# A change to a kernel

A Trainium2 kernel in Tile. Each change is traced through the code before it is run; then its result is given, and at the end why.

## The inputs

From the reference program:

~~~python
kernel_name = 'mk_seq_preln_d2_jaxref_r8_5db1d4'
~~~

The reference program's inputs, by name, type and shape:

~~~text
L0_attn_x: float32 [4, 512, 256]
L0_attn_Wq: float32 [256, 256]
L0_attn_bq: float32 [256]
L0_attn_Wkv: float32 [32, 256]
L0_attn_bkv: float32 [32]
L0_ffn_gate_w: float32 [2, 256]
L0_ffn_w_gate: float32 [2, 1024, 256]
L0_ffn_w_up: float32 [2, 1024, 256]
L0_ffn_w_down: float32 [2, 256, 1024]
L1_attn_W_xproj: float32 [48, 256]
L1_attn_W_dt: float32 [256, 32]
L1_attn_b_dt: float32 [256]
L1_attn_A_log: float32 [256, 8]
L1_attn_D_param: float32 [256]
L1_ffn_gate_w: float32 [64, 256]
L1_ffn_w_gate: float32 [64, 256, 176]
L1_ffn_w_up: float32 [64, 256, 176]
L1_ffn_w_down: float32 [64, 176, 256]
L1_ffn_sh_gate: float32 [352, 256]
L1_ffn_sh_up: float32 [352, 256]
L1_ffn_sh_down: float32 [256, 352]
~~~

## The kernel

This version passes the check below. Parts that the changes do not touch are left out, as marked.

~~~python
from contextlib import ExitStack, contextmanager
import concourse.bass as bass
import concourse.tile as tile
from concourse import mybir
from concourse._compat import with_exitstack
from concourse.masks import make_identity, make_upper_triangular
F32 = mybir.dt.float32
I32 = mybir.dt.int32
U32 = mybir.dt.uint32
BF16 = mybir.dt.bfloat16
AF = mybir.ActivationFunctionType
ALU = mybir.AluOpType
AX = mybir.AxisListType
P = 128
NB, L, D = 4, 512, 256
NJ = L // P
T = NB * L
H, HD = 16, 16
QKV = H * HD + 2 * HD
E0, FF = 2, 1024
NF = FF // P
NT0 = NJ + E0 - 1
NEAR = (2, 0, 0, 0)
RW0 = D + 2
NOBODY = 4096
NS, DTR = 8, 32
NBC = 2 * NS
NX = 2 * DTR
E1, F1, TOPK, CAP = 64, 176, 6, 64
FH = F1 // 2
FSH = 2 * F1
SH_CHUNKS = [(0, 128), (128, 128), (256, 96)]
XR = D + E1
TURNS = 30
EARLY = 24
AHEAD = 5
BEGUN = 1
PART = NB - 1
T2 = 2 * L
TP = PART * L
TL = T - T2
LEAD = 6
EPS = 1e-5
TINY = 2.0**-126
def _together(*gens):
    gens = [(g, n) for g, n in gens if n]
    done = [0] * len(gens)
    while any(d < n for d, (_, n) in zip(done, gens)):
        i = min(range(len(gens)), key=lambda k: (done[k] + 1) / gens[k][1] if done[k] < gens[k][1] else 9e9)
        gens[i][0][done[i]]()
        done[i] += 1
def _all(steps):
    try:
        while True:
            next(steps)
    except StopIteration as end:
        return end.value
def _each(steps):
    return lambda: next(steps, None)
@contextmanager
def _in_turn(tc):
    order = mybir.DependencyInfo(mybir.DependencyClass.NoSync, mybir.DependencyReason.DATA)
    traced = tc.nc.cur_bb.bb.instructions
    first = len(traced)
    yield
    last = {}
    for i in traced[first:]:
        if i.engine == mybir.EngineType.SP:
            continue
        if i.engine in last:
            tc.add_manual_dep(i, last[i.engine], order, reason="in turn")
        last[i.engine] = i.name
# ... lines 73 to 98 left out
):
    nc = tc.nc
    x_rows = x_in.rearrange("b (j p) d -> b p j d", p=P)
    const = ctx.enter_context(tc.tile_pool(name="const", bufs=1))
    keep = ctx.enter_context(tc.tile_pool(name="keep", bufs=1))
    dram = ctx.enter_context(tc.tile_pool(name="dram", bufs=1, space=bass.MemoryType.DRAM))
    xrow = dram.tile([T, XR], F32, name="xrow")
    ytabs = [dram.tile([2 * TP + P, D], F32, name=f"ytab{i}") for i in range(2)]
    ylast = dram.tile([2 * TL + P, D], F32, name="ylast")
    by_expert = [dram.tile([NT0 * P, RW0], F32, name=f"by_expert{b}") for b in range(NB)]
    back = [dram.tile([L, D], F32, name=f"back{b}") for b in range(NB)]
    xs = [keep.tile([P, NJ, D], F32, name=f"x{b}") for b in range(NB)]
    for b in range(2):
        nc.sync.dma_start(xs[b], x_rows[b])
    wqkv = const.tile([P, 2, QKV], F32, name="wqkv")
    nc.scalar.dma_start(wqkv[:, :, 0 : H * HD], wq_t.rearrange("(c p) o -> p c o", p=P))
    nc.scalar.dma_start(wqkv[:, :, H * HD : QKV], wkv_t.rearrange("(c p) o -> p c o", p=P))
    bias = const.tile([P, QKV], F32, name="bias")
    nc.scalar.dma_start(bias[:, 0 : H * HD], bq.partition_broadcast(P))
    nc.scalar.dma_start(bias[:, H * HD : QKV], bkv.partition_broadcast(P))
    gate0 = const.tile([P, 2, E0], F32, name="gate0")
    gate1 = const.tile([P, 2, E1], F32, name="gate1")
    wx = const.tile([P, 2, NX], F32, name="wx")
    wdt = const.tile([NX, D], F32, name="wdt")
    bdt = const.tile([P, 2], F32, name="bdt")
    dpar = const.tile([P, 2], F32, name="dpar")
    aneg = const.tile([P, 2, NS], F32, name="aneg")
    shg = const.tile([P, 2, FSH], F32, name="shg")
    shu = const.tile([P, 2, FSH], F32, name="shu")
    shd = const.tile([P, 3, D], F32, name="shd")
    ident = const.tile([P, P], F32, name="ident")
    make_identity(nc, ident)
    tri = const.tile([P, P], F32, name="tri")
    make_upper_triangular(nc, tri, 1.0, diag=False)
    all_ones = const.tile([P, P], F32, name="all_ones")
    nc.vector.memset(all_ones, 1.0)
    blank = const.tile([P, RW0], F32, name="blank")
    nc.vector.memset(blank, 0.0)
    nc.vector.memset(blank[:, D + 1 : RW0].bitcast(U32), NOBODY)
    token_i = const.tile([P, NJ], I32, name="token_i")
    nc.gpsimd.iota(token_i, pattern=[[P, NJ]], base=0, channel_multiplier=1)
    token = const.tile([P, NJ], F32, name="token")
    nc.vector.tensor_copy(token, token_i)
    tile_i = const.tile([P, NT0], I32, name="tile_i")
    nc.gpsimd.iota(tile_i, pattern=[[1, NT0]], base=0, channel_multiplier=0)
    tile_no = const.tile([P, NT0], F32, name="tile_no")
    nc.vector.tensor_copy(tile_no, tile_i)
    tile_at = const.tile([P, NJ], F32, name="tile_at")
    nc.vector.tensor_scalar_mul(tile_at, tile_no[:, 0:NJ], float(P))
    NK = 96
    nc.gpsimd.memset(wx[:, :, NBC:DTR], 0.0)
    sel = const.tile([NK, NBC, P], BF16, name="sel")
# ... lines 151 to 154 left out
    parts = const.tile([NK, L], BF16, name="parts")
    nc.gpsimd.memset(parts, 0.0)
    ones = const.tile([P, 1], F32, name="ones")
    nc.vector.memset(ones, 1.0)
    ends = const.tile([P, 2], F32, name="ends")
    nc.vector.memset(ends[:, 0:1], -1.0)
    nc.vector.memset(ends[:, 1:2], -2.0)
    eps = const.tile([P, 1], F32, name="eps")
    nc.vector.memset(eps, EPS)
    zero_row = blank[:, 0:D]
    rank = const.tile([P, L], F32, name="rank")
    behind_of = const.tile([P, 3], F32, name="behind_of")
# ... lines 167 to 169 left out
    iota_p = const.tile([P, 1], I32, name="iota_p")
    nc.gpsimd.iota(iota_p, pattern=[[0, 1]], base=0, channel_multiplier=1)
    odd = const.tile([P, 2], F32, name="odd")
    nc.vector.memset(odd, 0.0)
    spare = const.tile([P, 2], F32, name="spare")
# ... lines 175 to 177 left out
    lists01 = keep.tile([64, 2, CAP], F32, name="lists01")
    lists = keep.tile([64, 5, CAP], F32, name="lists")
    perm = keep.tile([64, E1], F32, name="perm")
    order = keep.tile([1, E1], I32, name="order")
    early = keep.tile([64, 1], F32, name="early")
    scores_t = keep.tile([64, 2, L], F32, name="scores_t")
    earlier = const.tile([64, E1], F32, name="earlier")
    same = const.tile([64, E1], F32, name="same")
# ... lines 186 to 198 left out
    second_of = const.tile([64, 1], F32, name="second_of")
# ... lines 200 to 202 left out
    number = const.tile([64, 1], F32, name="number")
    nc.vector.tensor_copy(number, iota_p[0:64, :])
    whole = const.tile([64, 2], F32, name="whole")
    nc.vector.memset(whole, 0.5)
    behind_done = const.tile([P, E1 // 2], F32, name="behind_done")
    nc.vector.memset(behind_done[:, 0:EARLY], float(T2))
    nc.vector.memset(behind_done[:, EARLY:], float(TP))
    masks = keep.tile([P, NJ, 2, E1], F32, name="masks")
    slot_tok = [keep.tile([P, E1 // 2], U32, name=f"slot_tok{i}") for i in range(3)]
    slot_row = [keep.tile([P, E1 // 2], U32, name=f"slot_row{i}") for i in range(3)]
    def moe_weights(g, pool):
        wgu = pool.tile([P, 2, 2, 2, F1], F32, tag="wgu", name=f"wgu{g}")
        wd = pool.tile([FH, 2, 2, D], F32, tag="wd", name=f"wd{g}")
        with tc.issue_after(chain["weights"].ins) if chain.get("weights") else ExitStack():
            e = nc.sync.value_load(order[0:1, 2 * g : 2 * g + 1], min_val=0, max_val=E1 - 2)
        pair = bass.ds(e, 2)
        nc.sync.dma_start(wgu[:, :, 0, :, :], wg1[pair].rearrange("e (p c) f -> p e c f", c=2))
        nc.sync.dma_start(wgu[:, :, 1, :, :], wu1[pair].rearrange("e (p c) f -> p e c f", c=2))
        chain["weights"] = nc.sync.dma_start(wd, wd1[pair].rearrange("e (p c) h -> p e c h", c=2))
        return wgu, wd
    with ExitStack() as st:
        first = st.enter_context(ExitStack())
        w0 = first.enter_context(tc.tile_pool(name="w0", bufs=1, side="right"))
        wk = st.enter_context(tc.tile_pool(name="wk", bufs=1))
        sm = st.enter_context(tc.tile_pool(name="sm", bufs=2))
        ps = st.enter_context(tc.tile_pool(name="ps", bufs=1, space=bass.MemoryType.PSUM))
        nc.scalar.dma_start(gate0, gate0_t.rearrange("(c p) e -> p c e", p=P))
        nc.scalar.dma_start(aneg, a_log.rearrange("(c p) n -> p c n", p=P))
        wg0 = w0.tile([P, E0, 2, FF], F32, name="wg0")
        wu0 = w0.tile([P, E0, 2, FF], F32, name="wu0")
        wd0 = w0.tile([P, E0, NF, D], F32, name="wd0")
# ... lines 234 to 243 left out
        rank_i = wk.tile([P, L], I32, tag="run", name="rank_i")
# ... lines 245 to 261 left out
        def layernorm(x, xn, name, tag="xnt", bufs=2, bank="tp"):
            stats = sm.tile([P, NJ, 6], F32, tag="stats", name=f"stats_{name}")
            mv = sm.tile([P, NJ, 2], F32, tag="mv", name=f"mv_{name}")
# ... lines 265 to 267 left out
            rstd = sm.tile([P, NJ], F32, tag="rstd", name=f"rstd_{name}")
# ... lines 269 to 275 left out
            xnt = wk.tile([P, 2, L], F32, tag=tag, name=f"xnt_{name}", bufs=bufs)
            for c in range(2):
                tp = ps.tile([P, L], F32, tag=bank, bufs=2, name=f"tp_{name}_{c}")
# ... lines 279 to 282 left out
        def zeros(i):
            with tc.issue_after(chain["fetch"].ins):
                for ytab in ytabs:
                    nc.sync.dma_start(ytab[i * P : (i + 1) * P, :], zero_row)
        stores, chain = {}, {}
        DATA = mybir.DependencyInfo(mybir.DependencyClass.Sync, mybir.DependencyReason.DATA)
        def apart(key, store):
            for other in stores.setdefault(key, []):
                tc.declare_no_dep(store.ins, other.ins, reason="the rows differ")
            stores[key].append(store)
        def behind(key, load):
            for store in stores[key]:
                tc.add_manual_dep(load.ins, store.ins.name, DATA, reason="reads the rows")
        def first_layer(b):
            x = xs[b]
            s = {}
            def attention():
                bank = "bc" if b else "tp"
                xn = wk.tile([P, NJ, D], F32, tag=("acc", "du", "delta")[b % 3], name=f"xna{b}")
                xnt = _all(layernorm(x, xn, f"a{b}", bank=bank))
                qkv = wk.tile([P, NJ, QKV], F32, tag="row", name=f"qkv{b}", bufs=3)
                for j in range(NJ):
                    pq = ps.tile([P, 512], F32, tag=bank, bufs=2, name=f"pq{b}_{j}")
# ... lines 306 to 314 left out
                prod = wk.tile(four, F32, tag="da", name=f"prod{b}", bufs=2)
                nc.vector.tensor_tensor(prod, q, k, ALU.mult)
                sc = sm.tile([P, NJ, H], F32, tag="sc", name=f"sc{b}")
                nc.vector.tensor_reduce(sc, prod, AX.X, ALU.add)
                nc.vector.tensor_scalar_mul(sc, sc, 1.0 / HD**0.5)
                ex = sm.tile([P, NJ, H], F32, tag="ex", name=f"ex{b}")
                nc.vector.tensor_tensor(ex, sc, sc, ALU.subtract)
                nc.scalar.activation(ex, ex, AF.Exp)
                rec = sm.tile([P, NJ, H], F32, tag="rec", name=f"rec{b}")
# ... lines 324 to 327 left out
            def gate():
                rows = wk.tile([P, NJ, RW0], F32, tag="row", name=f"xnf{b}", bufs=3)
                xnt = _all(layernorm(x, rows, f"f{b}"))
                pl = ps.tile([P, NJ, E0], F32, tag="tp", bufs=2, name=f"pl{b}")
# ... lines 332 to 337 left out
                pr = sm.tile(two, F32, tag="pr", name=f"pr{b}")
                nc.vector.tensor_copy(pr, pl)
                mx = sm.tile([P, NJ], F32, tag="mx", name=f"mx{b}")
# ... lines 341 to 346 left out
                m0 = sm.tile([P, NJ], F32, tag="m0", name=f"m0_{b}")
# ... lines 348 to 350 left out
                pp = ps.tile([P, 2, NJ], F32, tag="tp", bufs=2, name=f"pp{b}")
                nc.tensor.matmul(pp[:, 0, :], tri, m0, start=True, stop=True)
                nc.tensor.matmul(pp[:, 1, :], all_ones, m0, start=True, stop=True)
                upto = sm.tile([P, NJ], F32, tag="upto", name=f"upto{b}")
                nc.vector.tensor_tensor_scan(upto, all_ones[:, 0:NJ], pp[:, 1, :], 0.0, ALU.mult, ALU.add)
                before = sm.tile([P, NJ], F32, tag="before", name=f"before{b}")
                nc.vector.tensor_tensor(before, upto, pp[:, 1, :], ALU.subtract)
                nc.vector.tensor_tensor(before, before, pp[:, 0, :], ALU.add)
                begun = sm.tile([P, NJ], F32, tag="begun", name=f"begun{b}")
                tiles0 = sm.tile([P, 1], F32, tag="tiles0", name=f"tiles0_{b}")
                nc.vector.tensor_scalar(begun, tile_at, upto[:, NJ - 1 : NJ], None, ALU.is_lt, ALU.add, accum_out=tiles0)
                of1 = s["of1"] = keep.tile([1, NT0], I32, name=f"of1_{b}")
                nc.vector.tensor_scalar(of1, tile_no[0:1, :], tiles0[0:1, :], None, ALU.is_ge)
                rows0 = sm.tile([P, 1], F32, tag="rows0", name=f"rows0_{b}")
                nc.vector.tensor_scalar_mul(rows0, tiles0, float(P))
                other = sm.tile([P, NJ], F32, tag="other", name=f"other{b}")
# ... lines 367 to 369 left out
                if NEAR[b]:
# ... lines 371 to 373 left out
                    fills = s["fills"] = wk.tile(four, F32, tag="w", name=f"fills{b}", bufs=3)
# ... lines 375 to 381 left out
                    about = s["about"] = sm.tile([P, NJ, 2], F32, tag="about", name=f"about{b}", bufs=1)
                    nc.vector.tensor_copy(about[:, :, 0], rows[:, :, D])
                    nc.vector.tensor_scalar_add(about[:, :, 1], token, -float(NOBODY))
                at = sm.tile([P, NJ], U32, tag="at", name=f"at{b}")
# ... lines 386 to 401 left out
            def fetch(i):
                if i < NEAR[b]:
                    return
                xe = s["xe", i] = w0.tile([P, RW0], F32, tag="xe", name=f"xe{b}_{i}", bufs=5)
                chain["fetch"] = nc.sync.dma_start(xe, by_expert[b][bass.ts(i, P), :])
                behind(("by_expert", b), chain["fetch"])
            def turn(i):
                tp = ps.tile([P, 2, P], F32, tag="tp", bufs=2, name=f"tpe{b}_{i}")
# ... lines 410 to 422 left out
                xet = s["xet", i] = w0.tile([P, 2, P], F32, tag="xet", name=f"xet{b}_{i}", bufs=2)
# ... lines 424 to 429 left out
                pa = ps.tile([P, 2], F32, tag="tp", bufs=2, name=f"pa{b}_{i}")
# ... lines 431 to 434 left out
                prob = s["prob", i] = sm.tile([P, 1], F32, tag="prob", name=f"prob{b}_{i}")
                nc.vector.tensor_copy(prob, pa[:, 0:1])
                to = s["to", i] = sm.tile([P, 1], U32, tag="to0", name=f"to{b}_{i}")
                nc.vector.tensor_scalar_add(to, pa[:, 1:2], float(NOBODY))
            def hidden(i, f):
                pair = []
                cols = slice(f * L, (f + 1) * L)
                for w, n in ((wg0, "g"), (wu0, "u")):
                    t = ps.tile([P, L], F32, tag="gu", name=f"p{n}{b}_{i}_{f}", bufs=3)
# ... lines 444 to 447 left out
                sg = wk.tile([P, L], F32, tag="sg", name=f"sg{b}_{i}_{f}", bufs=2)
                nc.scalar.activation(sg, pair[0], AF.Silu)
                h = s["h", i, f] = w0.tile([P, L], F32, tag="h", name=f"h{b}_{i}_{f}", bufs=3)
                nc.vector.tensor_tensor(h, sg, pair[1], ALU.mult)
            def turned(i, f):
                th = ps.tile([P, NF // 2, P], F32, tag="tp", bufs=2, name=f"th{b}_{i}_{f}")
                for k in range(NF // 2):
                    nc.tensor.transpose(th[:, k, :], s["h", i, f][:, bass.ts(k, P)], ident)
                ht = s["ht", i, f] = w0.tile([P, NF // 2, P], F32, tag="ht", name=f"ht{b}_{i}_{f}", bufs=3)
                nc.scalar.copy(ht, th)
            def down(i, f):
                if f == 0:
                    s["po", i] = ps.tile([P, D], F32, tag="o", name=f"po{b}_{i}")
# ... lines 461 to 472 left out
                yo = w0.tile([P, D], F32, tag="yo", name=f"yo{b}_{i}", bufs=2)
# ... lines 474 to 485 left out
            def join():
                y = wk.tile([P, NJ, D], F32, tag="row", name=f"back{b}", bufs=3)
                load = nc.sync.dma_start(y, back[b].rearrange("(j p) d -> p j d", p=P))
                behind(("back", b), load)
                nc.vector.tensor_tensor(x, x, y, ALU.add)
            tiles = [(fetch, turn, hidden, turned, down, i) for i in range(NT0)]
            return attention, gate, tiles, join
        def gated_experts(tiles, joins):
            halves = [(t, f) for t in tiles for f in range(2)]
            def step(n):
                if n == 0:
                    for fetch, *_, i in tiles[0:3]:
                        fetch(i)
                    _, turn, *_, i = tiles[0]
                    turn(i)
                if n < len(halves):
                    (_, _, hidden, _, _, i), f = halves[n]
                    hidden(i, f)
                    if f == 0 and n // 2 + 3 < len(tiles):
                        fetch, *_, j = tiles[n // 2 + 3]
                        fetch(j)
                if 0 <= n - 1 < len(halves):
                    (*_, turned, _, i), f = halves[n - 1]
                    turned(i, f)
                if n < len(halves) and n % 2 == 0 and n // 2 + 1 < len(tiles):
                    _, turn, *_, j = tiles[n // 2 + 1]
                    turn(j)
                if 0 <= n - 2 < len(halves):
                    (*_, down, i), f = halves[n - 2]
                    down(i, f)
                    if (n - 1) % (2 * NT0) == 0 and n <= PART * 2 * NT0 + 1:
                        joins[(n - 1) // (2 * NT0) - 1]()
            return [lambda n=n: step(n) for n in range(len(halves) + 2)]
        chain = {}
        def greatest(best, v):
            for i in range(0, CAP, 8):
                nc.vector.max(best[:, i : i + 8], v)
                if i + 8 < CAP:
                    nc.vector.match_replace(v, best[:, i : i + 8], v, 0.0)
                if i % 16:
                    yield
        def second_layer(b):
            x = xs[b]
            s = {}
            def scan_inputs():
                xn = wk.tile([P, NJ, D], F32, tag="row", name=f"xns{b}", bufs=3)
                xnt = s["xnt"] = yield from layernorm(x, xn, f"s{b}")
                yield
                px = ps.tile([NX, L], F32, tag="tp", bufs=2, name=f"px{b}")
                for c in range(2):
                    nc.tensor.matmul(px, wx[:, c, :], xnt[:, c, :], start=(c == 0), stop=(c == 1))
                xd = wk.tile([NX, L], F32, tag="xd", name=f"xd{b}")
                nc.scalar.copy(xd[DTR:NX, :], px[DTR:NX, :])
                part = parts
                nc.scalar.copy(part[0:NBC, :], px[0:NBC, :])
                left = wk.tile([NBC, L], F32, tag="left", name=f"left{b}")
                nc.vector.tensor_tensor(left, px[0:NBC, :], part[0:NBC, :], ALU.subtract)
                mid = wk.tile([NBC, L], BF16, tag="mid", name=f"mid{b}")
                nc.vector.tensor_copy(mid, left)
                nc.vector.tensor_tensor(part[64 : 64 + NBC, :], left, mid, ALU.subtract)
                nc.scalar.copy(part[32 : 32 + NBC, :], mid)
                yield
                both = [P, 2, L]
                pos = wk.tile(both, F32, tag="w", name=f"sp_p{b}", bufs=3)
                ex = wk.tile(both, F32, tag="w", name=f"sp_e{b}", bufs=3)
                pds = []
                for c in range(2):
                    pd = ps.tile([P, L], F32, tag="bc", name=f"pd{b}_{c}", bufs=2)
                    pds.append(pd)
                    nc.tensor.matmul(pd, wdt[DTR:NX, bass.ts(c, P)], xd[DTR:NX, :], start=True, stop=True)
                    nc.scalar.activation(ex[:, c, :], pd, AF.Abs, bias=bdt[:, c : c + 1])
                nc.scalar.activation(ex, ex, AF.Exp, scale=-1.0)
# ... lines 558 to 560 left out
                u = wk.tile(both, F32, tag="da", name=f"sp_u{b}", bufs=2)
# ... lines 562 to 566 left out
                delta = s["delta"] = wk.tile(both, F32, tag="delta", name=f"delta{b}")
                nc.vector.tensor_tensor(delta, u, pos, ALU.add)
                du = s["du"] = wk.tile(both, F32, tag="du", name=f"du{b}")
                nc.vector.tensor_tensor(du, delta, xnt, ALU.mult)
            both = [P, 2, L]
            def row_copies(n, k):
                t = ps.tile([P, L], F32, tag="bc", name=f"bc{b}_{n}_{k}", bufs=2)
                nc.tensor.matmul(t, sel[:, k * NS + n, :], parts, start=True, stop=True)
                s["bc", k] = t.unsqueeze(1).to_broadcast(both)
            def decay(n):
                da = s["da", n] = wk.tile(both, F32, tag="da", name=f"da{b}_{n}", bufs=2)
                for c in range(2):
                    nc.scalar.activation(da[:, c, :], s["delta"][:, c, :], AF.Exp, scale=aneg[:, c, n : n + 1])
            def moved(n):
                w = s["w"] = wk.tile(both, F32, tag="w", name=f"w{b}_{n}", bufs=3)
                nc.vector.tensor_tensor(w, s["du"], s["bc", 0], ALU.mult)
            def scanned(n, c):
                da, w = s["da", n], s["w"]
                nc.vector.tensor_tensor_scan(w[:, c, :], da[:, c, :], w[:, c, :], 0.0, ALU.mult, ALU.add)
            def added(n):
                w = s["w"]
                if n == 0:
                    acc = s["acc"] = wk.tile(both, F32, tag="acc", name=f"acc{b}")
                    nc.vector.tensor_tensor(acc, w, s["bc", 1], ALU.mult)
                    for c in range(2):
                        nc.vector.scalar_tensor_tensor(
                            acc[:, c, :], s["xnt"][:, c, :], dpar[:, c : c + 1], acc[:, c, :], ALU.mult, ALU.add
                        )
                else:
                    nc.vector.tensor_tensor(w, w, s["bc", 1], ALU.mult)
                    if n == NS - 1:
                        s["last"] = w
                    elif b < PART - 1:
                        nc.gpsimd.dma_start(s["acc"], w, accum_op=ALU.add)
                    else:
                        nc.vector.tensor_tensor(s["acc"], s["acc"], w, ALU.add)
            def state(n):
                row_copies(n, 0)
                row_copies(n, 1)
                moved(n)
                decay(n)
                scanned(n, 0)
                scanned(n, 1)
                added(n)
# ... lines 611 to 625 left out
            def scan_out():
                acc = s["acc"]
                for i in range(NJ // 2):
                    half = (slice(None), slice(None), bass.ts(i, 2 * P))
                    nc.vector.tensor_tensor(acc[half], acc[half], s["last"][half], ALU.add)
                tps = []
                for i in range(NJ // 2):
                    tp = ps.tile([P, 2, D], F32, tag="tp", bufs=2, name=f"tpy{b}_{i}")
                    tps.append(tp)
                    for j in range(2):
                        for c in range(2):
                            nc.tensor.transpose(tp[:, j, bass.ts(c, P)], acc[:, c, bass.ts(2 * i + j, P)], ident)
                yield
                for i in range(NJ // 2):
                    nc.vector.tensor_tensor(x[:, 2 * i : 2 * i + 2, :], x[:, 2 * i : 2 * i + 2, :], tps[i], ALU.add)
            def scores():
                xr = s["xr"] = wk.tile([P, NJ, XR + 2], F32, tag="row", name=f"xr{b}", bufs=3)
                nc.vector.tensor_copy(xr[:, :, XR : XR + 2], ends.unsqueeze(1).to_broadcast([P, NJ, 2]))
                xnt = s["xnt3"] = yield from layernorm(x, xr, f"r{b}", "xnt3", 3)
                yield
                pl = ps.tile([P, NJ, E1], F32, tag="tp", bufs=2, name=f"pl1_{b}")
                for j in range(NJ):
                    for c in range(2):
                        nc.tensor.matmul(
                            pl[:, j, :], xnt[:, c, bass.ts(j, P)], gate1[:, c, :], start=(c == 0), stop=(c == 1)
                        )
                all_e = [P, NJ, E1]
                mx = sm.tile([P, NJ], F32, tag="mx", name=f"mx1_{b}")
                nc.vector.tensor_reduce(mx, pl, AX.X, ALU.max)
                lg = sm.tile(all_e, F32, tag="lg", name=f"lg{b}", bufs=1)
# ... lines 656 to 660 left out
                nc.vector.tensor_tensor(lg, lg, mx.unsqueeze(2).to_broadcast(all_e), ALU.mult)
                nc.vector.scalar_tensor_tensor(xr[:, :, D:XR], lg, TINY, lg, ALU.is_ge, ALU.mult)
                if b < PART:
                    keep_rows()
            rows_to = xrow[b * L : (b + 1) * L, :].rearrange("(j p) c -> p j c", p=P)
            def keep_rows():
                nc.sync.dma_start(rows_to[:, :, 0:D], s["xr"][:, :, 0:D])
            def turn_scores():
                tp = ps.tile([E1, L], F32, tag="tp", bufs=2, name=f"tps{b}")
                for j in range(NJ):
                    nc.tensor.transpose(tp[:, bass.ts(j, P)], s["xr"][:, j, D:XR], ident)
                nc.scalar.copy(scores_t[:, b % 2, :], tp)
            def keep_scores():
                pp = ps.tile([P, NJ, E1], F32, tag="tp", bufs=2, name=f"psc{b}")
                for j in range(NJ):
                    nc.tensor.matmul(pp[:, j, :], scores_t[:, b % 2, bass.ts(j, P)], perm, start=True, stop=True)
                sc = sm.tile([P, NJ, E1], F32, tag="ordered", name=f"ordered{b}", bufs=1)
                nc.scalar.copy(sc, pp)
                nc.sync.dma_start(rows_to[:, :, D:XR], sc)
            def choose():
                xr = s["xr"]
                if b == 0:
                    chain["mask"] = masks
                elif b > 1:
                    chain["mask"] = masks[:, 2 * (b % 2) : 2 * (b % 2) + 2, :, :]
                mask = chain["mask"]
                m8 = sm.tile([P, NJ, 8], F32, tag="m8", name=f"m8_{b}")
                rest = sm.tile([P, NJ, E1 + 2], F32, tag="rest", name=f"rest{b}", bufs=1)
                for j in range(NJ):
                    nc.vector.max(m8[:, j, :], xr[:, j, D:XR])
                nc.vector.tensor_copy(m8[:, :, TOPK:8], ends.unsqueeze(1).to_broadcast([P, NJ, 2]))
                for j in range(NJ):
                    nc.vector.match_replace(rest[:, j, :], m8[:, j, :], xr[:, j, D : XR + 2], -3.0)
                if b < 2:
                    nc.vector.tensor_scalar(mask[:, :, b, :], rest[:, :, 0:E1], -3.0, None, ALU.is_equal)
                else:
                    for h in range(2):
                        part = rest[:, 2 * h : 2 * h + 2, 0:E1]
                        nc.vector.tensor_scalar(mask[:, :, h, :], part, -3.0, None, ALU.is_equal)
                if b < PART:
                    turn_scores()
            def ranked(to):
                mask = chain["mask"]
                n = mask.shape[1]
                tp = ps.tile([P, n * P], F32, tag="tp", bufs=2, name=f"tpm{b}")
                for j in range(n):
                    nc.tensor.transpose(tp[:, bass.ts(j, P)], mask[:, j, :, :].rearrange("p k e -> p (k e)"), ident)
                v = wk.tile([P, L], F32, tag="run", name=f"rank{b}")[:, 0 : n * P]
                nc.vector.scalar_tensor_tensor(
                    v, rank[:, 0 : n * P], behind_of[:, b - 1 : b], tp, ALU.subtract, ALU.mult
                )
                best = sm.tile([P, CAP], F32, tag="best", name=f"best{b}", bufs=1)
                yield
                yield from greatest(best, v)
                for h in range(2):
                    nc.vector.tensor_copy(to[:, h, :], best[64 * h : 64 * h + 64, :])
            def shared(i):
                f0, fn = SH_CHUNKS[i]
                pair = []
                for w, n in ((shg, "g"), (shu, "u")):
                    t = ps.tile([P, L], F32, tag="gu", name=f"ps{n}{b}_{i}", bufs=3)
                    for c in range(2):
                        nc.tensor.matmul(
                            t[0:fn, :], w[:, c, f0 : f0 + fn], s["xnt3"][:, c, :], start=(c == 0), stop=(c == 1)
                        )
                    pair.append(t)
                sg = wk.tile([P, L], F32, tag="sg", name=f"ssg{b}_{i}", bufs=2)
                nc.scalar.activation(sg[0:fn, :], pair[0][0:fn, :], AF.Silu)
                h = mo.tile([P, L], F32, tag="sh", name=f"sh{b}_{i}", bufs=3)
                nc.vector.tensor_tensor(h[0:fn, :], sg[0:fn, :], pair[1][0:fn, :], ALU.mult)
                s["h", i] = h
            def shared_down():
                bank = {"tag": "gu", "bufs": 3} if b < PART else {"tag": "bc", "bufs": 2}
                for j in range(NJ):
                    po = ps.tile([P, D], F32, name=f"pso{b}_{j}", **bank)
                    for i, (_, fn) in enumerate(SH_CHUNKS):
                        nc.tensor.matmul(
                            po, s["h", i][0:fn, bass.ts(j, P)], shd[0:fn, i, :], start=(i == 0), stop=(i == 2)
                        )
                    nc.vector.tensor_tensor(x[:, j, :], x[:, j, :], po, ALU.add)
            states = [lambda n=n: state(n) for n in range(NS)]
            to = (None, lists01, lists[:, 1:3, :], lists[:, 3:5, :])[b]
            routing = [scores, lambda: (choose() for _ in range(1)), lambda: ranked(to)]
            more = [keep_scores] if b < PART else [keep_rows, turn_scores, keep_scores]
            shared_steps = [lambda i=i: shared(i) for i in range(3)] + [shared_down]
            return scan_inputs, states, states_in_turn, scan_out, routing, more, shared_steps
        def slots(i):
            n = (2, 3, 5)[i]
            v = wk.tile([P, L], F32, tag="run", name=f"merge{i}")[0:64, 0 : n * CAP]
            nc.vector.tensor_copy(v, (lists if i else lists01)[:, 0:n, :].rearrange("e n s -> e (n s)"))
            best = lists[:, 0, :] if i == 0 else sm.tile([64, CAP], F32, tag="slots", name=f"slots{i}", bufs=1)
            yield from greatest(best, v)
            chain["slots", i] = best
            if i == 0:
                in_order(best)
            tpt = ps.tile([CAP, E1], F32, tag="tp", bufs=2, name=f"tpt{i}")
            nc.tensor.matmul(tpt, best, perm, start=True, stop=True)
            by_pair = tpt.rearrange("s (g e) -> s e g", e=2)
            raw = sm.tile([P, E1 // 2], F32, tag="raw", name=f"raw{i}", bufs=1)
            for e in range(2):
                nc.vector.tensor_scalar(raw[64 * e : 64 * e + 64, :], by_pair[:, e, :], -1.0, float(T), ALU.mult, ALU.add)
            nc.vector.tensor_scalar_min(slot_tok[i], raw, float((T2, TP, T)[i] - 1))
            full = sm.tile([P, E1 // 2], F32, tag="full", name=f"full{i}")
            nc.vector.tensor_scalar(full, raw, float(T), None, ALU.is_lt)
            to = sm.tile([P, E1 // 2], F32, tag="to", name=f"to{i}")
            k = i // 2
            if k:
                new = sm.tile([P, E1 // 2], F32, tag="new", name="is_new")
                nc.vector.tensor_tensor(new, raw, behind_done, ALU.is_ge)
                nc.vector.tensor_tensor(full, full, new, ALU.mult)
                nc.vector.tensor_scalar(to, raw, float(T2), 0.0, ALU.subtract, ALU.max)
                nc.vector.tensor_scalar(to, to, odd[:, k : k + 1], spare[:, k : k + 1], ALU.add, ALU.subtract)
            else:
                nc.vector.tensor_scalar(to, raw, odd[:, k : k + 1], spare[:, k : k + 1], ALU.add, ALU.subtract)
            nc.vector.tensor_tensor(to, to, full, ALU.mult)
            nc.vector.tensor_scalar(slot_row[i], to, spare[:, k : k + 1], None, ALU.add)
        def in_order(best):
            full = sm.tile([64, 1], F32, tag="o_full", name="o_full", bufs=1)
            nc.vector.tensor_scalar(full, best[:, CAP - 1 : CAP], 0.0, None, ALU.is_gt)
            both = ps.tile([64, 1], F32, tag="tp", bufs=2, name="o_both")
            nc.tensor.matmul(both, same, full, start=True, stop=True)
            nc.vector.tensor_scalar(whole[:, 0:1], both, 2.0, 0.5, ALU.is_ge, ALU.mult)
            po = ps.tile([64, 3], F32, tag="tp", bufs=2, name="o_sums")
            nc.tensor.matmul(po[:, 0:2], earlier, whole, start=True, stop=True)
            nc.tensor.matmul(po[:, 2:3], all_ones[0:64, 0:64], whole[:, 0:1], start=True, stop=True)
            sums = sm.tile([64, 3], F32, tag="o_in", name="o_in", bufs=1)
            nc.vector.tensor_copy(sums, po)
            at = sm.tile([64, 4], F32, tag="o_at", name="o_at", bufs=1)
# ... lines 789 to 796 left out
            nc.vector.tensor_scalar(at[:, 3:4], at[:, 3:4], -1.0, float(T), ALU.mult, ALU.add)
            nc.vector.tensor_scalar(perm, rank[0:64, 0:E1], at[:, 3:4], None, ALU.is_equal)
            pn = ps.tile([1, E1], F32, tag="tp", bufs=2, name="o_numbers")
            nc.tensor.matmul(pn, number, perm, start=True, stop=True)
            chain["weights"] = chain["fetch"]
            nc.vector.tensor_copy(order, pn)
        NG = E1 // 2
        def routed(i, sums):
            s = {}
            def kind(g):
                return 2 if i else int(g >= EARLY)
            def gather(g):
                k = kind(g)
                n = (T2, TP, T)[k]
                assert ("slots", k) in chain
                xg = s["xg", g] = mo.tile([P, XR], F32, tag="xg", name=f"xg{i}_{g}", bufs=6)
                nc.gpsimd.indirect_dma_start(
                    out=xg,
                    out_offset=None,
                    in_=xrow[0:n, :],
                    in_offset=bass.IndirectOffsetOnAxis(ap=slot_tok[k][:, g : g + 1], axis=0),
                    bounds_check=n - 1,
                    oob_is_err=False,
                )
            def tokens(g):
                tp = ps.tile([P, 2, P], F32, tag="tp", bufs=2, name=f"mtp{i}_{g}")
                by_row = s["xg", g][:, 0:D].rearrange("s (p c) -> s c p", c=2)
                for c in range(2):
                    nc.tensor.transpose(tp[:, c, :], by_row[:, c, :], ident)
                xt = s["xt", g] = mo.tile([P, 2, P], F32, tag="xt", name=f"xt{i}_{g}")
                nc.scalar.copy(xt, tp)
            def up(g):
                wgu, _ = ahead[i, g]
                xt = s["xt", g]
                gu = ps.tile([P, 2, F1], F32, tag="gu", name=f"mgu{i}_{g}", bufs=3)
                for e in range(2):
                    rows = slice(e * CAP, (e + 1) * CAP)
                    for c in range(2):
                        nc.tensor.matmul(
                            gu[rows, :, :], xt[:, c, rows], wgu[:, e, :, c, :], start=(c == 0), stop=(c == 1)
                        )
                sg = mo.tile([P, F1], F32, tag="sg", name=f"msg{i}_{g}")
                nc.scalar.activation(sg, gu[:, 0, :], AF.Silu)
                s["gu", g] = sg, gu
            def multiply(g):
                sg, gu = s["gu", g]
                h = s["h", g] = mo.tile([P, F1], F32, tag="h", name=f"mh{i}_{g}")
                nc.vector.tensor_tensor(h, sg, gu[:, 1, :], ALU.mult)
            def turn(g):
                th = ps.tile([FH, 2, P], F32, tag="tp", bufs=2, name=f"mth{i}_{g}")
                by_row = s["h", g].rearrange("s (p c) -> s c p", c=2)
                for c in range(2):
                    nc.tensor.transpose(th[:, c, :], by_row[:, c, :], ident)
                ht = s["ht", g] = mo.tile([FH, 2, P], F32, tag="ht", name=f"mht{i}_{g}")
                nc.scalar.copy(ht, th)
            def down(g):
                _, wd = ahead[i, g]
                ht, xg = s["ht", g], s["xg", g]
                po = ps.tile([P, D], F32, tag="o", name=f"mpo{i}_{g}")
                for e in range(2):
                    rows = slice(e * CAP, (e + 1) * CAP)
                    for c in range(2):
                        nc.tensor.matmul(po[rows, :], ht[:, c, rows], wd[:, e, c, :], start=(c == 0), stop=(c == 1))
                dw = mo.tile([P, D], F32, tag="dw", name=f"mdw{i}_{g}", bufs=4)
                for e in range(2):
                    rows = slice(e * CAP, (e + 1) * CAP)
                    score = xg[rows, D + 2 * g + e : D + 2 * g + e + 1]
                    if e == 0:
                        nc.scalar.activation(dw[rows, :], po[rows, :], AF.Copy, scale=score)
                    else:
                        chain["scaled"] = nc.vector.tensor_scalar_mul(dw[rows, :], po[rows, :], score)
                nc.gpsimd.indirect_dma_start(
                    out=sums(g)[:, :],
                    out_offset=bass.IndirectOffsetOnAxis(ap=slot_row[kind(g)][:, g : g + 1], axis=0),
                    in_=dw,
                    in_offset=None,
                    bounds_check=2 * (TL if i else TP) + P - 1,
                    oob_is_err=True,
                    compute_op=ALU.add,
                )
            return gather, tokens, up, multiply, turn, down
        def by_token(tab, half, b):
            r0 = half * (tab.shape[0] - P) // 2 + b * L
            return tab[r0 : r0 + L, :].rearrange("(j p) d -> p j d", p=P)
        attend, gates, tiles, joins = zip(*(first_layer(b) for b in range(NB)))
        attend[0]()
        gates[0]()
        later_loads()
        experts = gated_experts([t for ts in tiles for t in ts], joins)
        halves = 2 * NT0
        attend[1]()
        experts.pop(0)()
        for step in experts[0:2]:
            step()
        gates[1]()
        others = [f for b in range(2, NB) for f in (attend[b], gates[b])]
        _together((experts[2 : halves - 1], halves - 3), (others, len(others)))
        experts.insert(0, None)
        for step in experts[halves : halves + LEAD]:
            step()
        zero = [lambda i=i: zeros(i) for i in range((2 * TP + P) // P)]
        layers = [second_layer(b) for b in range(NB)]
        shared, scored, routing = [], [], []
        _all(layers[0][0]())
        for b in range(PART):
            _, states, _, scan_out, next_routing, keep_scores, next_shared = layers[b]
            part = experts[(b + 1) * halves + LEAD : (b + 2) * halves + LEAD]
            shared, scored = shared + next_shared, scored + keep_scores
            if b == PART - 1:
                break
            scan = [states[0]]
            for n in range(1, NS):
                scan += [lambda n=n: _all(routing[n // 2]())] * (n % 2 and n // 2 < len(routing)) + [states[n]]
            _together((scan, len(scan)), (part, len(part)), (zero, len(zero)))
            routing, zero = next_routing[: 2 + b], []
            _all(layers[b + 1][0]())
            _all(scan_out())
        scan = [lambda f=f: _all(f()) for f in routing[0:2]] + [states[0], lambda: _all(routing[2]())]
        _together((scan, len(scan)), (part, len(part)))
        _all(slots(0))
        for step in scored[0:2]:
            step()
        first.close()
        mw0 = ctx.enter_context(tc.tile_pool(name="mw0", bufs=AHEAD, side="right", reuse_waits="tile"))
        mo = ctx.enter_context(tc.tile_pool(name="mo", bufs=2, side="right", reuse_waits="tile"))
        ahead = {(0, g): moe_weights(g, mw0) for g in range(AHEAD)}
        gather, tokens, up, multiply, turn, down = routed(0, lambda g: ytabs[g % 2 if g < TURNS else 0])
        def load_sums(b, table, engines):
            tiles = []
            for k in range(2):
                tag, bufs = [("w", 3), ("da", 2), ("w", 3), ("da", 2), ("w", 3), ("du", 1)][2 * b + k]
                y = wk.tile([P, NJ, D], F32, tag=tag, name=f"y{b}_{table}_{k}", bufs=bufs)
                engines[k].dma_start(y, by_token(ytabs[table], k, b))
                tiles.append(y)
            return tiles
        second = []
        def begin():
            for g in range(3):
                gather(g)
            tokens(0)
        def end(g):
            down(g)
            if g + AHEAD < NG:
                ahead[0, g + AHEAD] = moe_weights(g + AHEAD, mw0)
            if g == TURNS:
                second.extend(load_sums(b, 1, (nc.sync, nc.sync)) for b in range(PART))
            if g == NG - 1:
                with tc.issue_after(chain["scaled"].ins):
                    for b, tiles in enumerate(second):
                        for y in tiles:
                            nc.vector.tensor_tensor(xs[b], xs[b], y, ALU.add)
        pairs = [begin]
        for g in range(NG + 2):
            if g + 3 < NG:
                pairs.append(lambda g=g: gather(g + 3))
            if g < NG:
                pairs.append(lambda g=g: up(g))
            if 0 <= g - 1 < NG:
                pairs.append(lambda g=g: turn(g - 1))
            if g + 1 < NG:
                pairs.append(lambda g=g: tokens(g + 1))
            if g < NG:
                pairs.append(lambda g=g: multiply(g))
            if 0 <= g - 2 < NG:
                pairs.append(lambda g=g: end(g - 2))
        def more():
            pc = ps.tile([E1, 2], F32, tag="tp", bufs=2, name="pc")
# ... lines 964 to 969 left out
            left = sm.tile([E1, 2], F32, tag="left_open", name="left_open", bufs=1)
            nc.vector.scalar_tensor_tensor(
                left[:, 0:1], chain["slots", 0][:, CAP - 1 : CAP], 0.0, early, ALU.is_equal, ALU.mult
            )
            nc.vector.scalar_tensor_tensor(
                left[:, 1:2], chain["slots", 1][:, CAP - 1 : CAP], 0.0, left[:, 0:1], ALU.is_equal, ALU.max
            )
            nc.vector.tensor_tensor(left, left, pc, ALU.mult)
            new = sm.tile([E1, 1], F32, tag="count", name="count", bufs=1)
            nc.vector.tensor_reduce(new, left, AX.X, ALU.add)
            pn = ps.tile([1, 1], F32, tag="tp", bufs=2, name="pn")
            nc.tensor.matmul(pn, new, ones[0:E1, :], start=True, stop=True)
            chain["new"] = keep.tile([1, 1], I32, name="count_new")
            nc.vector.tensor_copy(chain["new"], pn)
        _, _, in_turn, scan_out, routing, _, _ = layers[PART - 1]
        inputs, _, last_in_turn, last_out, last_routing, late, last_shared = layers[PART]
        scan3, scan4 = _each(in_turn(BEGUN)), _each(last_in_turn(0))
        ins, out3, out4 = _each(inputs()), _each(scan_out()), _each(last_out())
        scored3, chosen3, ranked3 = (_each(f()) for f in routing)
        scored4, chosen4 = (_each(f()) for f in last_routing[0:2])
        slots3 = _each(slots(1))
        A, B = (2.4, scan3), (3.6, scan3)
        work = [(0.1, scan3), A, B, A, B, A, (1.2, joins[PART]), B, (2.0, ins), A, B, (2.0, ins), A, B, A, B, A, B]
        A, B = (2.4, scan4), (3.6, scan4)
        work += [(2.0, ins), (1.4, out3), (0.1, ins), (1.4, out3), (2.4, scored3), (2.0, ins), (1.8, scored3)]
        work += [(3.6, ins), (0.1, scan4), (0.9, scored3), A, (1.5, scored3), B, (2.3, chosen3), A, (0.5, ranked3)]
        work += [(1.8, ranked3)] * 2 + [B] + [(1.8, ranked3)] * 3 + [(1.8, slots3)] * 2 + [A]
        work += [(1.8, slots3)] * 3 + [(0.1, scored[2])]
        rest = [B] + [A, B] * (NS - 3)
        for n, item in enumerate(rest):
            part = shared[n * len(shared) // len(rest) : (n + 1) * len(shared) // len(rest)]
            work += [item] + [(1.0, step) for step in part]
        work += [(1.4, out4), (1.4, out4), (2.4, scored4), (1.8, scored4), (0.9, scored4), (1.5, scored4), (2.3, chosen4)]
        work += [(0.5, more)]
        with _in_turn(tc):
            for _, step in work[0:5]:
                step()
            total, spent, n = sum(t for t, _ in work[5:]), 0.0, 0
            for t, step in work[5:]:
                step()
                spent += t
                while n < len(pairs) * spent / total:
                    pairs[n]()
                    n += 1
            assert n == len(pairs)
        for step in last_shared:
            step()
        sums = [load_sums(b, 0, (nc.sync, nc.sync)) for b in range(PART)]
        for b in range(PART):
            for y in sums[b]:
                nc.vector.tensor_tensor(xs[b], xs[b], y, ALU.add)
            stored = nc.sync.dma_start(out[b].rearrange("(j p) d -> p j d", p=P), xs[b])
        nc.scalar.dma_start(out[PART].rearrange("(j p) d -> p j d", p=P), xs[PART])
        with tc.issue_after(stored.ins):
            any_new = nc.values_load(chain["new"][0:1, 0:1], min_val=0, max_val=2 * T * TOPK)
        with tc.If(any_new > 0):
            for i in range((2 * TL + P) // P):
                nc.sync.dma_start(ylast[i * P : (i + 1) * P, :], zero_row)
            chain["weights"] = None
            for step in late:
                step()
            _all(last_routing[2]())
            _all(slots(2))
            gather, tokens, up, multiply, turn, down = routed(1, lambda g: ylast)
            for g in range(NG):
                ahead[1, g] = moe_weights(g, mw0)
                for step in (gather, tokens, up, multiply, turn, down):
                    step(g)
            for b in range(PART - 1, NB):
                for k in range(2):
                    y = wk.tile([P, NJ, D], F32, tag="w", name=f"yl{b}_{k}", bufs=3)
                    nc.sync.dma_start(y, by_token(ylast, k, b - PART + 1))
                    nc.vector.tensor_tensor(xs[b], xs[b], y, ALU.add)
                nc.scalar.dma_start(out[b].rearrange("(j p) d -> p j d", p=P), xs[b])
_INS = [
# ... lines 1045 to 1066 left out
def kernel(**inputs):
# ... lines 1068 to 1074 left out
    for name, order in _INS:
        a = _np.asarray(inputs[name])
        a = _np.ascontiguousarray(a if order is None else a.transpose(order))
        arrays[f"in_{name}_dram"] = a
        args.append(nc.dram_tensor(f"in_{name}_dram", a.shape, _mybir.dt.from_np(a.dtype), kind="ExternalInput").ap())
    args.append(nc.dram_tensor("out_0_dram", (NB, L, D), _mybir.dt.float32, kind="ExternalOutput").ap())
# ... lines 1081 to 1085 left out
~~~

## The check

Each version is built for the chip and then run in the instruction-level simulator with its race detector on. The run must end, and the outputs must be finite and agree with the reference within bounds. A version can fail by a data race, a semaphore race, a deadlock, NaN or inf, wrong values, a read of memory that it has not written, or a refusal by the build. The simulator fills memory that was never written with NaN and refuses most reads of bytes that still belong to an earlier tile. Tile gives a tile its slot at its first write; tiles of one tag take their slots in the order in which the code first writes them, while other ready work may be reordered; a deadlock over slots is found when the kernel is built.

## Change 1, to the kernel above

~~~diff
--- before.py
+++ after.py
@@ -34,7 +34,6 @@
 TURNS = 30
 EARLY = 24
 AHEAD = 5
-BEGUN = 1
 PART = NB - 1
 T2 = 2 * L
 TP = PART * L
@@ -670,13 +669,6 @@
                 for j in range(NJ):
                     nc.tensor.transpose(tp[:, bass.ts(j, P)], s["xr"][:, j, D:XR], ident)
                 nc.scalar.copy(scores_t[:, b % 2, :], tp)
-            def keep_scores():
-                pp = ps.tile([P, NJ, E1], F32, tag="tp", bufs=2, name=f"psc{b}")
-                for j in range(NJ):
-                    nc.tensor.matmul(pp[:, j, :], scores_t[:, b % 2, bass.ts(j, P)], perm, start=True, stop=True)
-                sc = sm.tile([P, NJ, E1], F32, tag="ordered", name=f"ordered{b}", bufs=1)
-                nc.scalar.copy(sc, pp)
-                nc.sync.dma_start(rows_to[:, :, D:XR], sc)
             def choose():
                 xr = s["xr"]
                 if b == 0:
@@ -741,9 +733,19 @@
             states = [lambda n=n: state(n) for n in range(NS)]
             to = (None, lists01, lists[:, 1:3, :], lists[:, 3:5, :])[b]
             routing = [scores, lambda: (choose() for _ in range(1)), lambda: ranked(to)]
-            more = [keep_scores] if b < PART else [keep_rows, turn_scores, keep_scores]
+            more = [] if b < PART else [keep_rows, turn_scores, lambda: keep_scores(b, 1)]
             shared_steps = [lambda i=i: shared(i) for i in range(3)] + [shared_down]
             return scan_inputs, states, states_in_turn, scan_out, routing, more, shared_steps
+        def keep_scores(b, n):
+            pp = ps.tile([P, n * NJ, E1], F32, tag="tp", bufs=2, name=f"psc{b}")
+            for k in range(n):
+                for j in range(NJ):
+                    turned = scores_t[:, (b + k) % 2, bass.ts(j, P)]
+                    nc.tensor.matmul(pp[:, k * NJ + j, :], turned, perm, start=True, stop=True)
+            sc = wk.tile([P, 2 * NJ, E1], F32, tag="run", name=f"ordered{b}")[:, 0 : n * NJ, :]
+            nc.scalar.copy(sc, pp)
+            rows = xrow[b * L : (b + n) * L, D:XR].rearrange("(j p) c -> p j c", p=P)
+            nc.sync.dma_start(rows, sc)
         def slots(i):
             n = (2, 3, 5)[i]
             v = wk.tile([P, L], F32, tag="run", name=f"merge{i}")[0:64, 0 : n * CAP]
@@ -896,12 +898,12 @@
             step()
         zero = [lambda i=i: zeros(i) for i in range((2 * TP + P) // P)]
         layers = [second_layer(b) for b in range(NB)]
-        shared, scored, routing = [], [], []
+        shared, routing = [], []
         _all(layers[0][0]())
         for b in range(PART):
-            _, states, _, scan_out, next_routing, keep_scores, next_shared = layers[b]
+            _, states, _, scan_out, next_routing, _, next_shared = layers[b]
             part = experts[(b + 1) * halves + LEAD : (b + 2) * halves + LEAD]
-            shared, scored = shared + next_shared, scored + keep_scores
+            shared = shared + next_shared
             if b == PART - 1:
                 break
             scan = [states[0]]
@@ -911,10 +913,10 @@
             routing, zero = next_routing[: 2 + b], []
             _all(layers[b + 1][0]())
             _all(scan_out())
-        scan = [lambda f=f: _all(f()) for f in routing[0:2]] + [states[0], lambda: _all(routing[2]())]
-        _together((scan, len(scan)), (part, len(part)))
-        _all(slots(0))
-        for step in scored[0:2]:
+        ranked2 = _each(routing[2]())
+        routing = [lambda f=f: _all(f()) for f in routing[0:2]] + [ranked2]
+        _together((routing, len(routing)), (part[0:4], 4))
+        for step in part[4:]:
             step()
         first.close()
         mw0 = ctx.enter_context(tc.tile_pool(name="mw0", bufs=AHEAD, side="right", reuse_waits="tile"))
@@ -983,29 +985,32 @@
             nc.vector.tensor_copy(chain["new"], pn)
         _, _, in_turn, scan_out, routing, _, _ = layers[PART - 1]
         inputs, _, last_in_turn, last_out, last_routing, late, last_shared = layers[PART]
-        scan3, scan4 = _each(in_turn(BEGUN)), _each(last_in_turn(0))
+        scan3, scan4 = _each(in_turn(0)), _each(last_in_turn(0))
         ins, out3, out4 = _each(inputs()), _each(scan_out()), _each(last_out())
         scored3, chosen3, ranked3 = (_each(f()) for f in routing)
         scored4, chosen4 = (_each(f()) for f in last_routing[0:2])
-        slots3 = _each(slots(1))
+        slots2, slots3 = _each(slots(0)), _each(slots(1))
+        shares = iter(shared)
+        share = lambda: next(shares)()
+        begin2 = [ranked2, share, ranked2, ranked2, share, ranked2, ranked2, slots2, share] + [slots2] * 4
+        begin2 += [lambda: keep_scores(0, 2), scan3, scan3, share, scan3, share, share]
         A, B = (2.4, scan3), (3.6, scan3)
-        work = [(0.1, scan3), A, B, A, B, A, (1.2, joins[PART]), B, (2.0, ins), A, B, (2.0, ins), A, B, A, B, A, B]
+        work = [A, (1.0, share), B, (1.5, share), A, B, A, (1.2, joins[PART]), B, (2.0, ins), A, B]
+        work += [(2.0, ins), A, B, A, B, A, B]
         A, B = (2.4, scan4), (3.6, scan4)
         work += [(2.0, ins), (1.4, out3), (0.1, ins), (1.4, out3), (2.4, scored3), (2.0, ins), (1.8, scored3)]
         work += [(3.6, ins), (0.1, scan4), (0.9, scored3), A, (1.5, scored3), B, (2.3, chosen3), A, (0.5, ranked3)]
         work += [(1.8, ranked3)] * 2 + [B] + [(1.8, ranked3)] * 3 + [(1.8, slots3)] * 2 + [A]
-        work += [(1.8, slots3)] * 3 + [(0.1, scored[2])]
+        work += [(1.8, slots3)] * 3 + [(0.1, lambda: keep_scores(2, 1))]
         rest = [B] + [A, B] * (NS - 3)
         for n, item in enumerate(rest):
-            part = shared[n * len(shared) // len(rest) : (n + 1) * len(shared) // len(rest)]
-            work += [item] + [(1.0, step) for step in part]
-        work += [(1.4, out4), (1.4, out4), (2.4, scored4), (1.8, scored4), (0.9, scored4), (1.5, scored4), (2.3, chosen4)]
-        work += [(0.5, more)]
+            work += [item] + [(1.0, share)] * ((n + 1) * 4 // len(rest) - n * 4 // len(rest))
+        work += [(4.0, step) for step in (out4, out4, scored4, scored4, scored4, scored4, chosen4, more)]
         with _in_turn(tc):
-            for _, step in work[0:5]:
+            for step in begin2:
                 step()
-            total, spent, n = sum(t for t, _ in work[5:]), 0.0, 0
-            for t, step in work[5:]:
+            total, spent, n = sum(t for t, _ in work), 0.0, 0
+            for t, step in work:
                 step()
                 spent += t
                 while n < len(pairs) * spent / total:
~~~

### Trace

1. The diff, hunk by hunk.
   - Hunk 1 drops the constant `BEGUN`.
   - Hunk 2 removes the per-layer `keep_scores` (PSUM tag "tp", SBUF tag "ordered").
   - Hunk 3 adds an outer `keep_scores(b, n)`: `pp` [128, n*4, 64] in "tp", `sc` in tag "run" of `wk`, and one DMA into `xrow[.., D:XR]`. `more` is empty for b < 3.
   - Hunk 4 drops the list `scored`.
   - Hunk 5 replaces the run of `ranked(1)` to its end, `states[0]` of layer 2, `_all(slots(0))` and `scored[0:2]`, all before `first.close()`, with one step of `ranked2` and the expert steps.
   - Hunk 6 creates `slots2 = _each(slots(0))` and lists in `begin2` the rest of ranking, the merge, `keep_scores(0, 2)`, three `scan3` steps and six `share` steps. They run at the start of `_in_turn`. `scan3` becomes `in_turn(0)`.

2. `BEGUN` and scan counts. Does any use remain? The only use, `in_turn(BEGUN)`, is now `in_turn(0)`. The old calls of `scan3` were 1 + 7 A + 7 B = 15, with one state done earlier. The new ones are 3 in `begin2` plus 7 A + 7 B, so 17 = 1 + 2*8. `scan4`, also from 0, is called 1 + 5 + 11 = 17 times. The body of `states_in_turn` is left out, but the two counts agree.

3. `keep_scores(0, 2)` in PSUM. `pp` is 8*64 fp32 = 2048 bytes per partition, one bank, so it fits a "tp" slot. Each matmul has start and stop set and writes its own 64 columns. The Trainium skill's PSUM page says `first_mm` clears bits and not data, and nothing accumulates here, so the eight outputs survive. The matmul contracts 64 partitions of `scores_t` and `perm`, and ScalarE may read PSUM.

4. `sc` in tag "run". The base tile is [128, 8, 64] fp32 = 2 KiB, the size of `rank_i` [128, 512], so the slot does not grow. The order of first writes is `rank1`, `merge0`, `ordered0`, then `rank2` from `ranked3`. By the time `ordered0` is written, `greatest` over `merge0` is finished. Its DMA to `xrow` is an accessor of the tile, so the release waits for it. For n = 1, `[:, 0:4, :]` matches `pp` [128, 4, 64]. That suspicion closes.

5. Which scores does the call read? `turn_scores` writes `scores_t[:, b % 2, :]`: layer 0 into half 0 and layer 1 into half 1, both inside `choose`, before `begin2`. Layer 2 overwrites half 0 only in `chosen3`, after `keep_scores(0, 2)`. Then `keep_scores(2, 1)` reads half 0 and `keep_scores(3, 1)` half 1. The rows `xrow[0:1024, D:XR]` split as `(j p)` with j = 8, matching `k * NJ + j`. The first `gather` comes in `begin`, after `begin2`, so its rows are written earlier in the code.

6. Generator counts. `greatest` runs i = 0..56 and yields at 8, 24, 40, 56. `ranked` has one more yield before that, so six calls finish it: one in `routing`, five in `begin2`. `slots` needs five: one plus `[slots2] * 4`. The fifth call runs everything after `greatest`, including `in_order(best)` and `slot_tok[0]`. `assert ("slots", k) in chain` therefore holds when `gather(0)` is traced.

7. `share`. `shared` has 3*4 = 12 steps. `begin2` takes 6, the first line of `work` 2, and `rest` (11 items) takes 4 by `(n+1)*4//11 - n*4//11`. The first eight belong to layers 0 and 1, whose `xnt3` exists. The last four belong to layer 2 and come after `scored3`. `mo` is created before `begin2`. This count closes.

8. What else depended on `_all(slots(0))` standing before `first.close()`? `in_order` writes `perm`, `order` and `chain["weights"]`. The only printed write of `order` is its last line:
   `nc.vector.tensor_copy(order, pn)`.
   Its reader is `moe_weights`:
   `e = nc.sync.value_load(order[0:1, 2 * g : 2 * g + 1], min_val=0, max_val=E1 - 2)`.
   Does any such read now precede the write?

9. Directly after the pools `mw0` and `mo`, an unchanged line stands:
   `ahead = {(0, g): moe_weights(g, mw0) for g in range(AHEAD)}`.
   It is a dict comprehension and not a lambda, so it traces at once. For g = 0 it loads `order[0:1, 0:2]`'s first word, for g = 2 word 4, for g = 4 word 8. Before the change `_all(slots(0))` had already traced the copy into `order`. Now `slots(0)` is not even created until `slots2 = _each(slots(0))`, and its fifth step comes inside `begin2`, later still.

10. Can Tile's tracking turn this round? Dependencies follow the order of tracing: a read traced before the write gives a write-after-read edge, so the copy waits for the five loads and not the reverse. `chain.get("weights")` is still None at g = 0, so not even the `issue_after` edge exists there. `order` is a `keep` tile made by `keep.tile([1, E1], I32, name="order")`, without an initial value in the printed lines. The left-out setup lines near it could hold a write, but none is printed, and the passing order needed none.

11. Consequence. The SP queue loads five words of `order` that nothing has written, and they pick `wg1[pair]`, `wu1[pair]` and `wd1[pair]` through `bass.ds(e, 2)`. A middle trip, g = 30, is loaded in `end(25)`, after `in_order`, and reads good data; so does g = 31, the last. Only the first five pairs are hit, on every schedule. If the bytes were somehow defined, the weights would still not match the permutation that `perm` later gives to tokens and scores.

12. Weighing. The PSUM shape, the "run" slot, the halves of `scores_t` and all step counts close. The certain fault is the read of `order` ahead of its only printed write, with no possible schedule that repairs it. The forecast is a read of never-written memory at the first `value_load`. A build refusal of a tile read before any write, or wrong values through an unseen initialisation, are the lesser alternatives.

Verdict before the run: it reads memory that it has not written, or goes out of bounds (chance of passing: 4 in 100).

### Result

The version read memory that it had not written, or went out of bounds.

~~~text
RuntimeError: Attempt to read data for sbuf tensor order_157 (id: 44) accessed memory that's uninitialized
~~~

## Trying a fix

Steps 8 to 10 found this fault: `order_157` is the tile `order`, first loaded by `moe_weights(0, mw0)` in the eager `ahead` comprehension. The repair must trace all five initial loads after the fifth `slots2` step; placing them after `begin2` keeps the new overlap.

~~~diff
--- before.py
+++ after.py
@@ -922,5 +922,4 @@
         mw0 = ctx.enter_context(tc.tile_pool(name="mw0", bufs=AHEAD, side="right", reuse_waits="tile"))
         mo = ctx.enter_context(tc.tile_pool(name="mo", bufs=2, side="right", reuse_waits="tile"))
-        ahead = {(0, g): moe_weights(g, mw0) for g in range(AHEAD)}
         gather, tokens, up, multiply, turn, down = routed(0, lambda g: ytabs[g % 2 if g < TURNS else 0])
         def load_sums(b, table, engines):
@@ -1010,4 +1009,5 @@
             for step in begin2:
                 step()
+            ahead = {(0, g): moe_weights(g, mw0) for g in range(AHEAD)}
             total, spent, n = sum(t for t, _ in work), 0.0, 0
             for t, step in work:
~~~

The loads now follow `in_order`, so each `value_load` depends on the copy into `order`, and `chain["weights"]` is set. `ahead` is filled before `pairs` reaches `up(0)`; the five `mw0` slots are unchanged. `_in_turn` skips SP, where `end` already issues such loads. The remaining risk is a second fault in the moved merge, shared steps or left-out scan body, which the early stop hid; the printed counts make that less likely. Chance of passing: 80 in 100.

The patched version passed the check.

The run confirms that tracing the five first loads after `begin2` passes; the patched version was not run on a chip. It does not single out any hunk of the change as proven alone. The patch cures the fault. The loads are now traced behind the last three `scan3` and three `share` steps of `begin2`, later than the last `slots2` requires. The merge stays in `begin2`, and no other printed place reads `order` early.

## Why change 1 failed

The rule is to read only what has been written, and a dependency that Tile draws itself can protect a read only when the write is traced first. The first half comes from the stated check, the second from Tile, which draws its dependencies in the order in which the code is traced. Before the change, `_all(slots(0))` stood above the `ahead` line and protected it.

A chip would be harmed too: by the code, leftover words would choose rows of `wg1`, `wu1` and `wd1` for five pairs, while tokens and scores follow `perm`. Not run.

The trace in hindsight. Step 9 decided it: the dict comprehension is not a lambda, so it traces before `slots(0)` is created. Step 10 gives the right consequence, that the edge runs from read to write.

The count in step 6 of five calls for `slots` holds, and the place of the patch rests on it.

Step 2 leans on the left-out body of `states_in_turn`. Step 10 left open an unseen initial write of `order`; the failing run settles that none covered the bytes read. The patched version keeps the parts weighed in steps 3 to 7, and they passed the check there; that settles nothing about the chip. No run showed a second fault.

To carry over. When a change defers a producer into a list of later steps, check each line that is now traced between its old place and its new one, such as a comprehension that calls a loader, for reads of what the producer writes.
